# Moving the update-gate sigmoid behind the candidate tanh in unsplit GRU blocks, and renumbering the `s_z_in` waits for the split ones

A Trainium2 kernel in raw Bass, reviewed for correctness before it was run.

## The reference

~~~python
import numpy as np
import jax
import jax.numpy as jnp
def _softmax(x, axis=-1):
    return jax.nn.softmax(x, axis=axis)
def _gelu(x):
    return jax.nn.gelu(x, approximate=True)
def _silu(x):
    return jax.nn.silu(x)
def _sigmoid(x):
    return jax.nn.sigmoid(x)
def _layernorm(x, axis=-1, eps=1e-05):
    m = jnp.mean(x, axis=axis, keepdims=True)
    v = jnp.var(x, axis=axis, keepdims=True)
    return (x - m) / jnp.sqrt(v + eps)
def _scatter_add(tgt, idx, src, axis=0):
    return tgt.at[idx].add(src)
def _segment_sum(src, seg, n):
    return jax.ops.segment_sum(src, seg, n)
kernel_name = 'mk_rec_standalone_d1_rec_r8_c4306e'
def setup_inputs(seed: int=0):
    np.random.seed(seed)
    _w = jnp.asarray
    def _rec_inputs():
        import jax
        import jax.numpy as jnp
        _rk = jax.random.key(seed)
        r_input_ids = jnp.stack([jax.random.randint(jax.random.fold_in(jax.random.fold_in(_rk, 1), 0), (2048,), 106, 99921, jnp.int32), jax.random.randint(jax.random.fold_in(jax.random.fold_in(_rk, 1), 1), (2048,), 89, 99959, jnp.int32), jax.random.randint(jax.random.fold_in(jax.random.fold_in(_rk, 1), 2), (2048,), 2, 99940, jnp.int32), jax.random.randint(jax.random.fold_in(jax.random.fold_in(_rk, 1), 3), (2048,), 316, 99943, jnp.int32), jax.random.randint(jax.random.fold_in(jax.random.fold_in(_rk, 1), 4), (2048,), 169, 99593, jnp.int32), jax.random.randint(jax.random.fold_in(jax.random.fold_in(_rk, 1), 5), (2048,), 329, 99969, jnp.int32), jax.random.randint(jax.random.fold_in(jax.random.fold_in(_rk, 1), 6), (2048,), 114, 12496, jnp.int32), jax.random.randint(jax.random.fold_in(jax.random.fold_in(_rk, 1), 7), (2048,), 50, 99981, jnp.int32), jax.random.randint(jax.random.fold_in(jax.random.fold_in(_rk, 1), 8), (2048,), 92, 99987, jnp.int32), jax.random.randint(jax.random.fold_in(jax.random.fold_in(_rk, 1), 9), (2048,), 300, 99932, jnp.int32), jax.random.randint(jax.random.fold_in(jax.random.fold_in(_rk, 1), 10), (2048,), 24, 99983, jnp.int32), jax.random.randint(jax.random.fold_in(jax.random.fold_in(_rk, 1), 11), (2048,), 217, 99967, jnp.int32), jax.random.randint(jax.random.fold_in(jax.random.fold_in(_rk, 1), 12), (2048,), 96, 99965, jnp.int32), jax.random.randint(jax.random.fold_in(jax.random.fold_in(_rk, 1), 13), (2048,), 27, 99951, jnp.int32), jax.random.randint(jax.random.fold_in(jax.random.fold_in(_rk, 1), 14), (2048,), 333, 99890, jnp.int32), jax.random.randint(jax.random.fold_in(jax.random.fold_in(_rk, 1), 15), (2048,), 233, 99819, jnp.int32), jax.random.randint(jax.random.fold_in(jax.random.fold_in(_rk, 1), 16), (2048,), 104, 99995, jnp.int32), jax.random.randint(jax.random.fold_in(jax.random.fold_in(_rk, 1), 17), (2048,), 49, 99405, jnp.int32), jax.random.randint(jax.random.fold_in(jax.random.fold_in(_rk, 1), 18), (2048,), 173, 99990, jnp.int32), jax.random.randint(jax.random.fold_in(jax.random.fold_in(_rk, 1), 19), (2048,), 68, 99908, jnp.int32), jax.random.randint(jax.random.fold_in(jax.random.fold_in(_rk, 1), 20), (2048,), 58, 12490, jnp.int32), jax.random.randint(jax.random.fold_in(jax.random.fold_in(_rk, 1), 21), (2048,), 25, 99874, jnp.int32), jax.random.randint(jax.random.fold_in(jax.random.fold_in(_rk, 1), 22), (2048,), 14, 99866, jnp.int32), jax.random.randint(jax.random.fold_in(jax.random.fold_in(_rk, 1), 23), (2048,), 97, 99829, jnp.int32), jax.random.randint(jax.random.fold_in(jax.random.fold_in(_rk, 1), 24), (2048,), 185, 99903, jnp.int32), jax.random.randint(jax.random.fold_in(jax.random.fold_in(_rk, 1), 25), (2048,), 142, 99974, jnp.int32), jax.random.randint(jax.random.fold_in(jax.random.fold_in(_rk, 1), 26), (2048,), 64, 99770, jnp.int32), jax.random.randint(jax.random.fold_in(jax.random.fold_in(_rk, 1), 27), (2048,), 32, 99905, jnp.int32), jax.random.randint(jax.random.fold_in(jax.random.fold_in(_rk, 1), 28), (2048,), 89, 12462, jnp.int32), jax.random.randint(jax.random.fold_in(jax.random.fold_in(_rk, 1), 29), (2048,), 35, 99994, jnp.int32), jax.random.randint(jax.random.fold_in(jax.random.fold_in(_rk, 1), 30), (2048,), 203, 99911, jnp.int32), jax.random.randint(jax.random.fold_in(jax.random.fold_in(_rk, 1), 31), (2048,), 3, 99940, jnp.int32), jax.random.randint(jax.random.fold_in(jax.random.fold_in(_rk, 1), 32), (2048,), 15, 99969, jnp.int32), jax.random.randint(jax.random.fold_in(jax.random.fold_in(_rk, 1), 33), (2048,), 565, 99947, jnp.int32), jax.random.randint(jax.random.fold_in(jax.random.fold_in(_rk, 1), 34), (2048,), 221, 99937, jnp.int32), jax.random.randint(jax.random.fold_in(jax.random.fold_in(_rk, 1), 35), (2048,), 48, 99687, jnp.int32), jax.random.randint(jax.random.fold_in(jax.random.fold_in(_rk, 1), 36), (2048,), 85, 99979, jnp.int32), jax.random.randint(jax.random.fold_in(jax.random.fold_in(_rk, 1), 37), (2048,), 12, 12454, jnp.int32), jax.random.randint(jax.random.fold_in(jax.random.fold_in(_rk, 1), 38), (2048,), 37, 12499, jnp.int32), jax.random.randint(jax.random.fold_in(jax.random.fold_in(_rk, 1), 39), (2048,), 113, 99917, jnp.int32), jax.random.randint(jax.random.fold_in(jax.random.fold_in(_rk, 1), 40), (2048,), 6, 12492, jnp.int32), jax.random.randint(jax.random.fold_in(jax.random.fold_in(_rk, 1), 41), (2048,), 81, 99796, jnp.int32), jax.random.randint(jax.random.fold_in(jax.random.fold_in(_rk, 1), 42), (2048,), 37, 99799, jnp.int32), jax.random.randint(jax.random.fold_in(jax.random.fold_in(_rk, 1), 43), (2048,), 18, 99979, jnp.int32), jax.random.randint(jax.random.fold_in(jax.random.fold_in(_rk, 1), 44), (2048,), 146, 99921, jnp.int32), jax.random.randint(jax.random.fold_in(jax.random.fold_in(_rk, 1), 45), (2048,), 19, 12498, jnp.int32), jax.random.randint(jax.random.fold_in(jax.random.fold_in(_rk, 1), 46), (2048,), 67, 99859, jnp.int32), jax.random.randint(jax.random.fold_in(jax.random.fold_in(_rk, 1), 47), (2048,), 88, 12486, jnp.int32), jax.random.randint(jax.random.fold_in(jax.random.fold_in(_rk, 1), 48), (2048,), 199, 99913, jnp.int32), jax.random.randint(jax.random.fold_in(jax.random.fold_in(_rk, 1), 49), (2048,), 60, 99900, jnp.int32)], axis=1)
        r_input_mask = jax.random.randint(jax.random.fold_in(_rk, 2), (2048, 50), 1, 2, jnp.int32)
        return (r_input_ids, r_input_mask)
    r_input_ids, r_input_mask = _rec_inputs()
    def _L0_rec_setup():
        import jax, jax.numpy as jnp
        import numpy as np
        V = 12500
        H = 128
        B = 1024
        T = 50
        def _gru_scan(x, kernel, rec_kernel, bias):
            b_i, b_r = (bias[0], bias[1])
            xp = jnp.einsum('bth,hk->btk', x, kernel) + b_i
            def step(h, xt):
                rec = h @ rec_kernel + b_r
                xz, xr, xh = jnp.split(xt, 3, axis=-1)
                rz, rr, rh = jnp.split(rec, 3, axis=-1)
                z = jax.nn.sigmoid(xz + rz)
                r = jax.nn.sigmoid(xr + rr)
                hh = jnp.tanh(xh + r * rh)
                h_new = z * h + (1.0 - z) * hh
                return (h_new, h_new)
            h0 = jnp.zeros((x.shape[0], rec_kernel.shape[0]), dtype=x.dtype)
            _, hs = jax.lax.scan(step, h0, jnp.swapaxes(xp, 0, 1))
            return jnp.swapaxes(hs, 0, 1)
        key = jax.random.key(seed)
        k1, k2, k3, k4 = jax.random.split(key, 4)
        input_ids = jax.random.randint(k1, (B, T), 0, V + 1, dtype=jnp.int64)
        input_mask = jnp.ones((B, T), dtype=jnp.int64)
        emb_table = jax.random.normal(k2, (V + 1, H), dtype=jnp.float32) * 0.05
        gru_kernel = jax.random.normal(k3, (H, 3 * H), dtype=jnp.float32) * 0.05
        gru_rec_kernel = jax.random.normal(k4, (H, 3 * H), dtype=jnp.float32) * 0.05
        gru_bias = jnp.zeros((2, 3 * H), dtype=jnp.float32)
        return {'input_ids': input_ids, 'input_mask': input_mask, 'emb_table': emb_table, 'gru_kernel': gru_kernel, 'gru_rec_kernel': gru_rec_kernel, 'gru_bias': gru_bias}
    _L0_rec_all = _L0_rec_setup()
    _L0_rec_in = {k: v for k, v in _L0_rec_all.items() if k in ('emb_table', 'gru_kernel', 'gru_rec_kernel', 'gru_bias')}
    del _L0_rec_all
    return {'r_input_ids': r_input_ids, 'r_input_mask': r_input_mask, 'L0_rec_emb_table': _L0_rec_in['emb_table'], 'L0_rec_gru_kernel': _L0_rec_in['gru_kernel'], 'L0_rec_gru_rec_kernel': _L0_rec_in['gru_rec_kernel'], 'L0_rec_gru_bias': _L0_rec_in['gru_bias']}
def reference(r_input_ids, r_input_mask, L0_rec_emb_table, L0_rec_gru_kernel, L0_rec_gru_rec_kernel, L0_rec_gru_bias):
    import jax
    import jax.numpy as jnp
    def _L0_rec_ref(input_ids, input_mask, emb_table, gru_kernel, gru_rec_kernel, gru_bias):
        import jax, jax.numpy as jnp
        import numpy as np
        V = 12500
        H = 128
        B = 1024
        T = 50
        def _gru_scan(x, kernel, rec_kernel, bias):
            b_i, b_r = (bias[0], bias[1])
            xp = jnp.einsum('bth,hk->btk', x, kernel) + b_i
            def step(h, xt):
                rec = h @ rec_kernel + b_r
                xz, xr, xh = jnp.split(xt, 3, axis=-1)
                rz, rr, rh = jnp.split(rec, 3, axis=-1)
                z = jax.nn.sigmoid(xz + rz)
                r = jax.nn.sigmoid(xr + rr)
                hh = jnp.tanh(xh + r * rh)
                h_new = z * h + (1.0 - z) * hh
                return (h_new, h_new)
            h0 = jnp.zeros((x.shape[0], rec_kernel.shape[0]), dtype=x.dtype)
            _, hs = jax.lax.scan(step, h0, jnp.swapaxes(xp, 0, 1))
            return jnp.swapaxes(hs, 0, 1)
        x = emb_table[input_ids]
        hs = _gru_scan(x, gru_kernel, gru_rec_kernel, gru_bias)
        lengths = jnp.sum(input_mask, axis=1).astype(jnp.int32)
        last = jnp.take_along_axis(hs, (lengths - 1)[:, None, None], axis=1)[:, 0]
        logits = last @ emb_table.T
        return logits
    y = _L0_rec_ref(r_input_ids, r_input_mask, L0_rec_emb_table, L0_rec_gru_kernel, L0_rec_gru_rec_kernel, L0_rec_gru_bias)
    return y
_drawn_inputs = setup_inputs
def setup_inputs(seed=0):
    import zlib
    import numpy as np
    out = dict(_drawn_inputs(seed))
    spreads = {'L0_rec_gru_bias': (0.0, 0.1)}
    factors = {}
    for name, (base, spread) in spreads.items():
        noise = np.random.default_rng([zlib.crc32(name.encode()), seed]).standard_normal(out[name].shape)
        drawn = base * np.exp(spread * noise) if base else spread * noise
        out[name] = jnp.asarray(drawn.astype(out[name].dtype))
    for name, factor in factors.items():
        out[name] = (out[name] * factor).astype(out[name].dtype)
    return out
~~~

## The kernel before

This version passed the check below.

~~~python
from contextlib import ExitStack
from dataclasses import dataclass
import concourse.bass as bass
from concourse import mybir
F32 = mybir.dt.float32
F32R = mybir.dt.float32r
I32 = mybir.dt.int32
U32 = mybir.dt.uint32
ALU = mybir.AluOpType
ACT = mybir.ActivationFunctionType
AX = mybir.AxisListType
P = 128
LANE = 512
HALF = LANE // 2
LANES = 4
CHUNK = 512
BANK = 512
BIG = 1.0e30
HUGE = 3.0e38
COPIES = 128
@dataclass
class Block:
    lane: int
    c0: int
    width: int
    t: int
    prev: int
    slots: list
    uses: list
    freed: int
    split: bool = False
    parts: int = 0
    vocab: int = -1
    front: range = range(0)
    behind: range = range(0)
    early: bool = False
    joint: bool = False
    rec: int = 0
@dataclass
class Pair:
    tile: int
    v0: int
    width: int
    parts: int
def schedule(T):
    lanes = [(lane, 0, LANE) for lane in range(LANES)]
    a, b = (3, 0, HALF), (3, HALF, HALF)
    order = [lanes[0], lanes[1]] * T + [lanes[2], a, lanes[2], b] * (T // 2) + [a, b] * (T - T // 2)
    def units(g):
        if g < 2 * T:
            return 0, 0, False
        return (1, 1, False) if order[g][2] == LANE else (2, 0, True)
    return order, 2 * T, units, [range(0, 4), range(4, 6), range(6, 8)]
def plan(T, chunks):
    order, split_from, units, groups = schedule(T)
    RING = 8
    taken = [0] * (2 * LANES)
    latest = [-1] * (2 * LANES)
    filled, user = [0] * RING, [-1] * RING
    blocks, place = [], 0
    for g, (lane, c0, width) in enumerate(order):
        halves = range(2 * lane + c0 // HALF, 2 * lane + (c0 + width) // HALF)
        t = taken[halves[0]]
        assert all(taken[h] == t for h in halves)
        slots = [(place + i) % RING for i in range(len(halves))]
        place += len(halves)
        freed = max(user[s] for s in slots)
        for s in slots:
            filled[s] += 1
            user[s] = g
        blocks.append(Block(lane, c0, width, t, max(latest[h] for h in halves), slots, [filled[s] for s in slots], freed))
        blocks[g].split = g >= split_from and t > 0
        for h in halves:
            taken[h] += 1
            latest[h] = g
    assert all(n == T for n in taken)
    follower, parts = [None] * (2 * LANES), 0
    wanted = [False] * len(blocks)
    for g in reversed(range(len(blocks))):
        b = blocks[g]
        for h in range(2 * b.lane + b.c0 // HALF, 2 * b.lane + (b.c0 + b.width) // HALF):
            if follower[h] is None or blocks[follower[h]].split:
                wanted[g] = True
            follower[h] = g
    for g, b in enumerate(blocks):
        if wanted[g]:
            parts += 1
            b.parts = parts
    for i in range(len(chunks)):
        blocks[4 * i].vocab = i
    unit = 0
    for g, b in enumerate(blocks):
        front, behind, b.early = units(g)
        b.front, b.behind = range(unit, unit + front), range(unit + front, unit + front + behind)
        unit += front + behind
        b.joint = not b.split
        b.rec = (blocks[g - 1].rec if g > 0 else 0) + (1 if b.joint else 2)
    assert unit % 2 == 0
    pairs = []
    for group in groups:
        for i, (v0, width) in enumerate(chunks):
            for h in group:
                parts = blocks[latest[h]].parts if i == 0 else 0
                for b in blocks:
                    if 2 * len(pairs) in (*b.front, *b.behind):
                        assert blocks.index(b) > max(latest[h], 4 * len(chunks) - 4)
                pairs.append(Pair(2 * h, v0, width, parts))
    assert len(pairs) == 2 * LANES * len(chunks)
    return blocks, pairs, unit // 2
def gru_logits(nc, ids, mask, emb, w_in, w_rec, bias, out):
    B, T = ids.shape
    V, H = emb.shape
    G = 3 * H
    NT = B // P
    TPL = LANE // P
    SETS = 2
    FULL = V // CHUNK
    REST = V - FULL * CHUNK
    TPC = CHUNK // P
    VP = V + V % 2
    SLOTS = 4
    STORES = 4
    PUTS = 4
    UPP = 2
    WHOLE = [(j, P) for j in range(TPC)]
    RAGGED = [(j, min(P, REST - j * P)) for j in range((REST + P - 1) // P)]
    CHUNKS = [(FULL * CHUNK, REST)] + [(c * CHUNK, CHUNK) for c in range(FULL)]
    FREEZE = V + COPIES
    assert H == P and B == LANES * LANE and len(RAGGED) == 2
    blocks, pairs, BESIDE = plan(T, CHUNKS)
    table = nc.dram_tensor("gate_table", [FREEZE + 1, G], F32).ap()
    out_v = out.rearrange("(p n) v -> p n v", n=NT)
    with ExitStack() as ctx:
        def sb(name, shape, dt=F32):
            return ctx.enter_context(nc.sbuf_tensor(name, shape, dt))
        def psum(name, shape):
            return ctx.enter_context(nc.psum_tensor(name, shape, F32))
        def sem(name):
            return ctx.enter_context(nc.semaphore(name))
        ident = sb("ident", [P, P], F32R)
        w_in_sb = sb("w_in_sb", [P, G])
        w_in_hi = sb("w_in_hi", [P, G], F32R)
        w_in_lo = sb("w_in_lo", [P, G], F32R)
        w_rec_sb = sb("w_rec_sb", [P, G])
        w_rec_hi = sb("w_rec_hi", [P, G], F32R)
        w_rec_lo = sb("w_rec_lo", [P, G], F32R)
        bias_sb = sb("bias_sb", [P, 2, 3])
        zr_bias = sb("zr_bias", [P, 2])
        warm = sb("warm", [P, SETS])
        nan_row = sb("nan_row", [P, NT])
        index = sb("index", [P, NT, T], U32)
        gathered = sb("gathered", [P, STORES, TPC, G], F32R)
        state = sb("state", [P, LANES, LANE])
        state_hi = sb("state_hi", [P, LANES, LANE], F32R)
        state_lo = sb("state_lo", [P, LANES, LANE], F32R)
        table_rows = sb("table_rows", [P, STORES, TPC, G])
        emb_rows = sb("emb_rows", [P, SLOTS, TPC, H])
        embT_hi = sb("embT_hi", [P, VP], F32R)
        embT_lo = sb("embT_lo", [P, VP], F32R)
        logits = sb("logits", [P, PUTS * UPP, CHUNK])
        length = sb("length", [P, NT])
        last = sb("last", [P, NT])
        wrap = sb("wrap", [P, NT])
        bad = sb("bad", [P, NT])
        copy_int = sb("copy_int", [P, 1], I32)
        copy_f = sb("copy_f", [P, 1])
        steps_sb = table_rows[:].rearrange("p k n g -> p (k n g)")[:, 0:3 * SETS * LANE].rearrange("p (a b c) -> p a b c", a=3, b=SETS)
        r_sb, cand, kept = steps_sb[:, 0], steps_sb[:, 1], steps_sb[:, 2]
        rowsT_hi = state_hi[:, 2:4]
        rowsT_lo = state_lo[:, 2:4]
        freeze_row = state[0:1, 2, 0:G]
        scratch = logits[:].rearrange("p n v -> p (n v)")
        ids_sb = scratch[:, 0:NT * T].bitcast(I32)
        mask_sb = scratch[:, NT * T:2 * NT * T].bitcast(I32)
        row_f = scratch[:, 2 * NT * T:3 * NT * T]
        flag_f = scratch[:, 3 * NT * T:4 * NT * T]
        t_int = scratch[:, 4 * NT * T:(4 * NT + 1) * T].bitcast(I32)
        t_f32 = scratch[:, (4 * NT + 1) * T:(4 * NT + 2) * T]
        z_ps = psum("z_ps", [P, SETS, BANK])
        r_ps = psum("r_ps", [P, SETS, BANK])
        c_ps = psum("c_ps", [P, SETS, BANK])
        x_ps = psum("x_ps", [P, 2, CHUNK])
        s_ids = sem("s_ids")
        s_w_in = sem("s_w_in")
        s_small = sem("s_small")
        s_zeroed = sem("s_zeroed")
        s_ident = sem("s_ident")
        s_iota = sem("s_iota")
        s_bias = sem("s_bias")
        s_w_in_parts = sem("s_w_in_parts")
        s_w_rec_parts = sem("s_w_rec_parts")
        s_math = sem("s_math")
        s_freeze_row = sem("s_freeze_row")
        s_freeze_out = sem("s_freeze_out")
        s_copies = sem("s_copies")
        s_emb = [sem(f"s_emb{s}") for s in range(SLOTS)]
        s_rowsT_ps = sem("s_rowsT_ps")
        s_rowsT_hi = sem("s_rowsT_hi")
        s_rowsT_lo = sem("s_rowsT_lo")
        s_proj = sem("s_proj")
        s_proj_dve = sem("s_proj_dve")
        s_proj_act = sem("s_proj_act")
        s_table = [sem(f"s_table{k}") for k in range(STORES)]
        s_gather = [sem(f"s_gather{s}") for s in range(2 * STORES)]
        s_turned = sem("s_turned")
        s_rec = sem("s_rec")
        s_z_in = sem("s_z_in")
        s_r = sem("s_r")
        s_z = sem("s_z")
        s_scaled = sem("s_scaled")
        s_cand = sem("s_cand")
        s_kept = sem("s_kept")
        s_new = sem("s_new")
        s_start = sem("s_start")
        s_state = sem("s_state")
        s_state_hi = sem("s_state_hi")
        s_state_lo = sem("s_state_lo")
        s_rows = sem("s_rows")
        s_rowsT = sem("s_rowsT")
        s_hi = sem("s_hi")
        s_lo = sem("s_lo")
        s_unit = sem("s_unit")
        s_copied = [sem(f"s_copied{j}") for j in range(UPP)]
        s_out = [sem(f"s_out{p}") for p in range(PUTS)]
        def tiles_at(i):
            return RAGGED if i == 0 else WHOLE
        def width_at(i):
            return CHUNKS[i][1]
        def rows_at(rows, i):
            return rows[bass.ds(CHUNKS[i][0], CHUNK), :].rearrange("(p n) h -> p n h", n=TPC)
        def ragged_rows(j, m):
            return slice(FULL * CHUNK + j * P, FULL * CHUNK + j * P + m)
        def tiles_made(i):
            before = 0 if i == 0 else len(RAGGED) + TPC * (i - 1)
            return before, before // 2
        def stores_of(k, i):
            return len(range(k, i, STORES)) + (len(RAGGED) - 1 if k == 0 and i > 0 else 0)
        def tile_rows(slot, n):
            return gathered[:, slot // 2, 2 * (slot % 2) + n]
        def tiles_of(b):
            first = b.lane * TPL + b.c0 // P
            return [(n, b.slots[n // 2], n % 2, first + n) for n in range(b.width // P)]
        def chunk_rows(i):
            return emb[bass.ds(CHUNKS[i][0], CHUNK), :].rearrange("(n p) h -> p n h", p=P)
        block = ctx.enter_context(nc.Block())
        @block.sync
        def _(sp):
            sp.dma_start(w_in_sb[:], w_in).then_inc(s_w_in, 16)
            def load_rows(i):
                s = i % SLOTS
                if i == 0:
                    for j, m in RAGGED:
                        sp.dma_start(emb_rows[0:m, 0, j, :], emb[ragged_rows(j, m), :]).then_inc(s_emb[0], 16)
                else:
                    sp.dma_start(emb_rows[:, s], rows_at(emb, i)).then_inc(s_emb[s], 16)
            def store_rows(i):
                k = i % STORES
                sp.wait_ge(s_proj_dve, tiles_made(i + 1)[1])
                sp.wait_ge(s_proj_act, tiles_made(i + 1)[1])
                if i > 0:
                    sp.dma_start(rows_at(table, i), table_rows[:, k]).then_inc(s_table[k], 16)
                    return
                for j, m in RAGGED:
                    sp.dma_start(table[ragged_rows(j, m), :], table_rows[0:m, 0, j, :]).then_inc(s_table[0], 16)
                j, m = RAGGED[-1]
                last_row = table_rows[m - 1:m, 0, j, :].rearrange("p (a g) -> p a g", a=1)
                sp.dma_start(table[V:V + COPIES, :].rearrange("(a n) g -> a n g", a=1),
                             last_row.to_broadcast([1, COPIES, G])).then_inc(s_copies, 16)
            for i in range(SLOTS):
                load_rows(i)
            sp.dma_start(ids_sb, ids.rearrange("(p n) t -> p (n t)", n=NT)).then_inc(s_ids, 16)
            sp.dma_start(mask_sb, mask.rearrange("(p n) t -> p (n t)", n=NT)).then_inc(s_ids, 16)
            sp.dma_start(w_rec_sb[:], w_rec).then_inc(s_small, 16)
            with nc.allow_non_contiguous_dma(reason="768 words of bias, once"):
                for k in range(2):
                    sp.dma_start(bias_sb[:, k, :], bias[k].rearrange("(g p) -> p g", p=P)).then_inc(s_small, 16)
            sp.wait_ge(s_freeze_row, 2)
            sp.dma_start(table[FREEZE:FREEZE + 1, :], freeze_row).then_inc(s_freeze_out, 16)
            for i in range(len(CHUNKS)):
                if i + SLOTS < len(CHUNKS):
                    sp.wait_ge(s_rowsT_ps, i + 1)
                    load_rows(i + SLOTS)
                store_rows(i)
            sp.wait_ge(s_rowsT_ps, len(CHUNKS))
            for j, m in RAGGED:
                sp.dma_start(emb_rows[0:m, 0, j, :], emb[ragged_rows(j, m), :]).then_inc(s_rows, 16)
            for i in range(1, len(CHUNKS)):
                sp.wait_ge(s_rowsT, i)
                sp.dma_start(emb_rows[:, 0], chunk_rows(i)).then_inc(s_rows, 16)
            for u, pair in enumerate(pairs):
                p = u % PUTS
                for j in range(UPP):
                    sp.wait_ge(s_copied[j], u + 1)
                sp.dma_start(out_v[:, pair.tile:pair.tile + UPP, bass.ds(pair.v0, pair.width)],
                             logits[:, p * UPP:(p + 1) * UPP, 0:pair.width]).then_inc(s_out[p], 16)
            for p in range(PUTS):
                sp.wait_ge(s_out[p], 16 * len(range(p, len(pairs), PUTS)))
        @block.gpsimd
        def _(pool):
            nc.gpsimd.memset(ident[:].bitcast(F32), 0.0).then_inc(s_zeroed, 1)
            nc.gpsimd.iota(t_int, pattern=[[1, T]], base=0, channel_multiplier=0).then_inc(s_iota, 1)
            nc.gpsimd.iota(copy_int[:], pattern=[[0, 1]], base=1, channel_multiplier=1).then_inc(s_iota, 1)
            pool.wait_ge(s_zeroed, 1)
            nc.gpsimd.affine_select(out=ident[:], in_=ident[:].bitcast(F32), compare_op=ALU.not_equal, fill=1.0, base=0,
                                    pattern=[[-1, P]], channel_multiplier=1).then_inc(s_ident, 1)
            if VP > V:
                nc.gpsimd.memset(embT_hi[:, V:VP].bitcast(F32), 0.0)
                nc.gpsimd.memset(embT_lo[:, V:VP].bitcast(F32), 0.0)
            for lane in range(2):
                nc.gpsimd.memset(state[:, lane], 0.0).then_inc(s_start, 1)
            for k in range(STORES):
                pool.wait_ge(s_table[k], 16 * stores_of(k, len(CHUNKS)))
            pool.wait_ge(s_freeze_out, 16)
            pool.wait_ge(s_copies, 16)
            pool.wait_ge(s_math, MATH_STEPS)
            for b in blocks:
                for i, slot, n, tile in tiles_of(b):
                    if b.freed >= 0:
                        if i == 0:
                            pool.wait_ge(s_turned, b.freed + 1)
                        elif i < 3:
                            pool.wait_ge(s_rec, blocks[b.freed + 1].rec if i == 2 else blocks[b.freed].rec + 1)
                        else:
                            pool.wait_ge(s_z_in, b.freed + 2)
                    nc.gpsimd.indirect_dma_start(
                        tile_rows(slot, n).bitcast(F32), None, table,
                        bass.IndirectOffsetOnAxis(ap=index[:, tile, b.t:b.t + 1], axis=0)).then_inc(s_gather[slot], 16)
        @block.tensor
        def _(pe):
            pe.wait_ge(s_ident, 1)
            def turn_rows(bank, slot, tiles):
                for j, m in tiles:
                    turned = nc.tensor.transpose(x_ps[:, bank, j * P:j * P + m], emb_rows[0:m, slot, j, :],
                                                 ident[0:m, 0:m].bitcast(F32))
                return turned
            def transpose_rows(i):
                pe.wait_ge(s_emb[i % SLOTS], 16 * (len(range(i % SLOTS, i + 1, SLOTS)) + (i % SLOTS == 0) * (len(RAGGED) - 1)))
                if i >= 2:
                    pe.wait_ge(s_rowsT_lo, i - 1)
                turn_rows(i % 2, i % SLOTS, tiles_at(i)).then_inc(s_rowsT_ps, 1)
            def project(i):
                pe.wait_ge(s_rowsT_lo, i + 1)
                for j, m in tiles_at(i):
                    if i > 0 and j < len(tiles_at(i - 1)):
                        pe.wait_ge((s_proj_dve, s_proj_act)[j % 2], tiles_made(i - 1)[1] + j // 2 + 1)
                    bank = (z_ps, r_ps)[j // 2][0:m, j % 2, 0:G]
                    high = rowsT_hi[:, i % 2, j * P:j * P + m]
                    low = rowsT_lo[:, i % 2, j * P:j * P + m]
                    nc.tensor.matmul(bank, high, w_in_hi[:], start=True, stop=False)
                    nc.tensor.matmul(bank, high, w_in_lo[:], start=False, stop=False)
                    nc.tensor.matmul(bank, low, w_in_hi[:], start=False, stop=True).then_inc(s_proj, 1)
            transpose_rows(0)
            transpose_rows(1)
            pe.wait_ge(s_w_in_parts, 2)
            for i in range(len(CHUNKS)):
                project(i)
                if i + 2 < len(CHUNKS):
                    transpose_rows(i + 2)
            pe.wait_ge(s_small, 16 * 3)
            pe.wait_ge(s_w_rec_parts, 2)
            pe.wait_ge(s_proj_dve, tiles_made(len(CHUNKS))[1])
            pe.wait_ge(s_proj_act, tiles_made(len(CHUNKS))[1])
            def add_rows(bank, b, gate, first):
                for n, slot, k, _ in tiles_of(b):
                    turned = nc.tensor.matmul(bank[:, n * P:(n + 1) * P].bitcast(F32R),
                                              tile_rows(slot, k)[:, gate * H:(gate + 1) * H],
                                              ident[:], is_transpose=True, start=(first and n == 0), stop=True,
                                              skip_group_check=True)
                return turned
            def add_state(bank, h, gate, first):
                return nc.tensor.matmul(bank, w_rec_sb[:, gate * H:(gate + 1) * H], h, start=first, stop=True,
                                        skip_group_check=True)
            def add_high(bank, high, gate, first):
                cols = slice(gate * H, (gate + 1) * H)
                nc.tensor.matmul(bank, w_rec_hi[:, cols], high, start=first, stop=True, skip_group_check=True)
                return nc.tensor.matmul(bank, w_rec_lo[:, cols], high, start=False, stop=True, skip_group_check=True)
            def add_low(bank, low, gate):
                return nc.tensor.matmul(bank, w_rec_hi[:, gate * H:(gate + 1) * H], low, start=False, stop=True,
                                        skip_group_check=True)
            def vocabulary(i):
                pe.wait_ge(s_rows, 16 * (len(RAGGED) + i))
                if i > 0:
                    pe.wait_ge(s_lo, i)
                turn_rows(0, 0, tiles_at(i)).then_inc(s_rowsT, 1)
            def unit(pair, j, bank):
                even = pair.width + pair.width % 2
                lane, n = (pair.tile + j) // TPL, (pair.tile + j) % TPL
                high = state_hi[:, lane, n * P:(n + 1) * P]
                low = state_lo[:, lane, n * P:(n + 1) * P]
                nc.tensor.matmul(bank[:, 0:even], high, embT_hi[:, bass.ds(pair.v0, even)], start=True, stop=False)
                nc.tensor.matmul(bank[:, 0:even], high, embT_lo[:, bass.ds(pair.v0, even)], start=False, stop=False)
                nc.tensor.matmul(bank[:, 0:even], low, embT_hi[:, bass.ds(pair.v0, even)],
                                 start=False, stop=True).then_inc(s_unit, 1)
            def unit_beside(w):
                u, j = w // UPP, w % UPP
                pair = pairs[u]
                if u == 0:
                    pe.wait_ge(s_lo, len(CHUNKS))
                else:
                    pe.wait_ge(s_copied[j], u)
                if pair.parts and j == 0:
                    pe.wait_ge(s_state_lo, pair.parts)
                unit(pair, j, x_ps[:, j])
            def step(g, b):
                h, high, low = (s[:, b.lane, b.c0:b.c0 + b.width] for s in (state, state_hi, state_lo))
                z_bank, r_bank, c_bank = (t[:, g % SETS, 0:b.width] for t in (z_ps, r_ps, c_ps))
                for slot, use in zip(b.slots, b.uses):
                    pe.wait_ge(s_gather[slot], 16 * 2 * use)
                pe.wait_ge(s_z, g + 1)
                add_rows(r_bank, b, 1, True)
                if b.t == 0:
                    pe.wait_ge(s_start, 2 if b.lane < 2 else 4)
                if g >= SETS:
                    pe.wait_ge(s_state, max(b.prev, g - SETS) + 1)
                if not b.split:
                    add_state(c_bank, h, 2, True)
                    add_state(r_bank, h, 1, False).then_inc(s_rec, 1)
                    add_rows(z_bank, b, 0, True)
                    add_state(z_bank, h, 0, False).then_inc(s_z_in, 1)
                else:
                    pe.wait_ge(s_state_hi, blocks[b.prev].parts)
                    add_high(r_bank, high, 1, False)
                    add_high(c_bank, high, 2, True)
                    pe.wait_ge(s_state_lo, blocks[b.prev].parts)
                    add_low(r_bank, low, 1).then_inc(s_rec, 1)
                    add_low(c_bank, low, 2).then_inc(s_rec, 1)
                    add_rows(z_bank, b, 0, True)
                    add_high(z_bank, high, 0, False)
                    add_low(z_bank, low, 0).then_inc(s_z_in, 1)
                if b.vocab >= 0:
                    vocabulary(b.vocab)
                for w in b.front:
                    unit_beside(w)
                pe.wait_ge(s_scaled, g + 1)
                add_rows(c_bank, b, 2, False).then_inc(s_turned, 1)
                for w in b.behind:
                    unit_beside(w)
            for g, b in enumerate(blocks):
                step(g, b)
            for u in range(BESIDE, len(pairs)):
                i, pair = u - BESIDE, pairs[u]
                for j in range(UPP):
                    if i != 1:
                        pe.wait_ge(s_copied[j], u if i == 0 else u - 1)
                    if i == 1 and j == 0:
                        pe.wait_ge(s_state, len(blocks))
                    if pair.parts and j == 0:
                        pe.wait_ge(s_state_lo, pair.parts)
                    unit(pair, j, (x_ps, z_ps)[i % 2][:, j])
        @block.scalar
        def _(act):
            def table_high(i):
                act.wait_ge(s_rowsT_ps, i + 1)
                if i >= 2:
                    act.wait_ge(s_proj, tiles_made(i - 1)[0])
                nc.scalar.copy(rowsT_hi[:, i % 2, 0:width_at(i)], x_ps[:, i % 2, 0:width_at(i)]).then_inc(s_rowsT_hi, 1)
            def table_tiles(i):
                for j, m in tiles_at(i)[1::2]:
                    act.wait_ge(s_proj, tiles_made(i)[0] + j + 1)
                    if i >= STORES and j == 1:
                        act.wait_ge(s_table[i % STORES], 16 * stores_of(i % STORES, i))
                        if i == STORES:
                            act.wait_ge(s_copies, 16)
                    nc.scalar.copy(table_rows[0:m, i % STORES, j, :], (z_ps, r_ps)[j // 2][0:m, 1, 0:G]).then_inc(s_proj_act, 1)
            table_high(0)
            for i in range(len(CHUNKS)):
                if i + 1 < len(CHUNKS):
                    table_high(i + 1)
                table_tiles(i)
            act.wait_ge(s_bias, 1)
            for b in range(SETS):
                nc.scalar.activation(warm[:, b:b + 1], zr_bias[:, b:b + 1], ACT.Sigmoid).then_inc(s_z, 1)
            def high_part(i):
                v0, width = CHUNKS[i]
                act.wait_ge(s_rowsT, i + 1)
                nc.scalar.copy(embT_hi[:, bass.ds(v0, width)], x_ps[:, 0, 0:width]).then_inc(s_hi, 1)
            def copy_unit(u, j, bank):
                pair, p = pairs[u], u % PUTS
                act.wait_ge(s_unit, UPP * u + j + 1)
                if u >= PUTS:
                    act.wait_ge(s_out[p], 16 * (u // PUTS))
                nc.scalar.activation(logits[:, p * UPP + j, 0:pair.width], bank[:, 0:pair.width], ACT.Identity,
                                     bias=nan_row[:, pair.tile + j:pair.tile + j + 1]).then_inc(s_copied[j], 1)
            def gate(g, b):
                r, new = r_sb[:, g % SETS, 0:b.width], cand[:, g % SETS, 0:b.width]
                r_bank, z_bank, c_bank = (t[:, g % SETS, 0:b.width] for t in (r_ps, z_ps, c_ps))
                act.wait_ge(s_rec, b.rec if b.joint else b.rec - 1)
                nc.scalar.activation(r, r_bank, ACT.Sigmoid, bias=zr_bias[:, 1:2]).then_inc(s_r, 1)
                act.wait_ge(s_z_in, g + 1)
                nc.scalar.activation(z_bank, z_bank, ACT.Sigmoid, bias=zr_bias[:, 0:1]).then_inc(s_z, 1)
                if b.vocab >= 0:
                    high_part(b.vocab)
                if b.early:
                    for w in b.front:
                        copy_unit(w // UPP, w % UPP, x_ps[:, w % UPP])
                act.wait_ge(s_turned, g + 1)
                nc.scalar.activation(new, c_bank, ACT.Tanh, bias=bias_sb[:, 0, 2:3]).then_inc(s_cand, 1)
                for w in (*(() if b.early else b.front), *b.behind):
                    copy_unit(w // UPP, w % UPP, x_ps[:, w % UPP])
            for g, b in enumerate(blocks):
                gate(g, b)
            for u in range(BESIDE, len(pairs)):
                copy_unit(u, 0, (x_ps, z_ps)[(u - BESIDE) % 2][:, 0])
        @block.vector
        def _(dve):
            nc.vector.memset(freeze_row[:, 0:H], BIG).then_inc(s_freeze_row, 1)
            nc.vector.memset(freeze_row[:, H:G], 0.0).then_inc(s_freeze_row, 1)
            def split(high, low, whole, s_parts):
                nc.vector.tensor_copy(high, whole).then_inc(s_parts, 1)
                dve.wait_ge(s_parts, 1)
                nc.vector.tensor_tensor(low, whole, high.bitcast(F32), ALU.subtract).then_inc(s_parts, 1)
            dve.wait_ge(s_w_in, 16)
            split(w_in_hi[:], w_in_lo[:], w_in_sb[:], s_w_in_parts)
            def table_low(i):
                dve.wait_ge(s_rowsT_hi, i + 1)
                k, width = i % 2, width_at(i)
                nc.vector.tensor_tensor(rowsT_lo[:, k, 0:width], x_ps[:, k, 0:width], rowsT_hi[:, k, 0:width].bitcast(F32),
                                        ALU.subtract).then_inc(s_rowsT_lo, 1)
            def table_tiles(i):
                for j, m in tiles_at(i)[0::2]:
                    dve.wait_ge(s_proj, tiles_made(i)[0] + j + 1)
                    if i >= STORES and j == 0:
                        dve.wait_ge(s_table[i % STORES], 16 * stores_of(i % STORES, i))
                        if i == STORES:
                            dve.wait_ge(s_copies, 16)
                    nc.vector.tensor_copy(table_rows[0:m, i % STORES, j, :], (z_ps, r_ps)[j // 2][0:m, 0, 0:G]).then_inc(s_proj_dve, 1)
            def weights():
                dve.wait_ge(s_small, 16 * 3)
                nc.vector.tensor_tensor(zr_bias[:], bias_sb[:, 0, 0:2], bias_sb[:, 1, 0:2], ALU.add).then_inc(s_bias, 1)
                split(w_rec_hi[:], w_rec_lo[:], w_rec_sb[:], s_w_rec_parts)
            steps = [0]
            def chained(ins):
                steps[0] += 1
                ins.then_inc(s_math, 1)
                dve.wait_ge(s_math, steps[0])
            def last_positions():
                dve.wait_ge(s_ids, 32)
                dve.wait_ge(s_iota, 2)
                chained(nc.vector.tensor_copy(copy_f[:], copy_int[:]))
                chained(nc.vector.tensor_reduce(length[:], mask_sb.rearrange("p (n t) -> p n t", t=T), AX.X, ALU.add))
                chained(nc.vector.tensor_scalar(length[:], length[:], -1.0, None, ALU.add))
                chained(nc.vector.tensor_scalar(wrap[:], length[:], 0.0, float(T), ALU.is_lt, ALU.mult))
                chained(nc.vector.tensor_tensor(last[:], length[:], wrap[:], ALU.add))
            def nan_rows():
                chained(nc.vector.tensor_scalar(bad[:], last[:], 0.0, None, ALU.is_lt))
                chained(nc.vector.tensor_scalar(wrap[:], last[:], float(T - 1), None, ALU.is_gt))
                chained(nc.vector.tensor_tensor(bad[:], bad[:], wrap[:], ALU.add))
                chained(nc.vector.tensor_scalar(bad[:], bad[:], HUGE, HUGE, ALU.mult, ALU.mult))
                chained(nc.vector.tensor_tensor(nan_row[:], bad[:], bad[:], ALU.subtract))
            def token_rows():
                chained(nc.vector.tensor_copy(row_f, ids_sb))
                chained(nc.vector.tensor_scalar(flag_f, row_f, 0.0, float(V), ALU.is_lt, ALU.mult))
                chained(nc.vector.tensor_tensor(row_f, row_f, flag_f, ALU.add))
                chained(nc.vector.tensor_scalar(flag_f, row_f, float(V - 1), copy_f[:, 0:1], ALU.is_gt, ALU.mult))
                chained(nc.vector.tensor_scalar(row_f, row_f, 0.0, float(V - 1), ALU.max, ALU.min))
                chained(nc.vector.tensor_tensor(row_f, row_f, flag_f, ALU.add))
            def behind_last():
                chained(nc.vector.tensor_copy(t_f32, t_int))
                chained(nc.vector.tensor_tensor(flag_f.rearrange("p (n t) -> p n t", t=T),
                                        t_f32.rearrange("p (a t) -> p a t", a=1).to_broadcast([P, NT, T]),
                                        last[:].rearrange("p (n a) -> p n a", a=1).to_broadcast([P, NT, T]), ALU.is_gt))
                chained(nc.vector.scalar_tensor_tensor(out=index[:].rearrange("p n t -> p (n t)"), in0=flag_f,
                                                       scalar=float(FREEZE), in1=row_f, op0=ALU.mult, op1=ALU.max))
            between = {1: weights, 2: last_positions, 3: nan_rows, 5: token_rows, 7: behind_last}
            table_low(0)
            for i in range(len(CHUNKS)):
                if i + 1 < len(CHUNKS):
                    table_low(i + 1)
                table_tiles(i)
                if i in between:
                    between[i]()
            assert steps[0] == MATH_STEPS
            def state_parts(g, b):
                h, high, low = (s[:, b.lane, b.c0:b.c0 + b.width] for s in (state, state_hi, state_lo))
                dve.wait_ge(s_state, g + 1)
                nc.vector.tensor_copy(high, h).then_inc(s_state_hi, 1)
                dve.wait_ge(s_state_hi, b.parts)
                nc.vector.tensor_tensor(low, h, high.bitcast(F32), ALU.subtract).then_inc(s_state_lo, 1)
            def low_part(i):
                v0, width = CHUNKS[i]
                dve.wait_ge(s_hi, i + 1)
                nc.vector.tensor_tensor(embT_lo[:, bass.ds(v0, width)], x_ps[:, 0, 0:width],
                                        embT_hi[:, bass.ds(v0, width)].bitcast(F32), ALU.subtract).then_inc(s_lo, 1)
            def update(g, b):
                h = state[:, b.lane, b.c0:b.c0 + b.width]
                z, r, new, kept_b, c_bank = (t[:, g % SETS, 0:b.width] for t in (z_ps, r_sb, cand, kept, c_ps))
                dve.wait_ge(s_rec, b.rec)
                dve.wait_ge(s_r, g + 1)
                nc.vector.scalar_tensor_tensor(out=c_bank, in0=c_bank, scalar=bias_sb[:, 1, 2:3], in1=r,
                                               op0=ALU.add, op1=ALU.mult).then_inc(s_scaled, 1)
                if g > 0 and blocks[g - 1].parts:
                    state_parts(g - 1, blocks[g - 1])
                dve.wait_ge(s_z, g + 1 + SETS)
                nc.vector.tensor_tensor(kept_b, z, h, ALU.mult).then_inc(s_kept, 1)
                if b.vocab >= 0:
                    low_part(b.vocab)
                dve.wait_ge(s_cand, g + 1)
                nc.vector.scalar_tensor_tensor(out=c_bank, in0=z, scalar=-1.0, in1=new, op0=ALU.add, op1=ALU.mult).then_inc(s_new, 1)
                dve.wait_ge(s_kept, g + 1)
                dve.wait_ge(s_new, g + 1)
                nc.vector.tensor_tensor(h, kept_b, c_bank, ALU.subtract).then_inc(s_state, 1)
            for g, b in enumerate(blocks):
                update(g, b)
                if g == 3:
                    for lane in range(2, 4):
                        nc.vector.memset(state[:, lane], 0.0).then_inc(s_start, 1)
            state_parts(len(blocks) - 1, blocks[-1])
            for u in range(BESIDE, len(pairs)):
                pair, p = pairs[u], u % PUTS
                dve.wait_ge(s_unit, UPP * u + 2)
                if u >= PUTS:
                    dve.wait_ge(s_out[p], 16 * (u // PUTS))
                nc.vector.tensor_scalar(logits[:, p * UPP + 1, 0:pair.width], (x_ps, z_ps)[(u - BESIDE) % 2][:, 1, 0:pair.width],
                                        nan_row[:, pair.tile + 1:pair.tile + 2], None, ALU.add).then_inc(s_copied[1], 1)
MATH_STEPS = 5 + 5 + 6 + 3
_INS = ['r_input_ids', 'r_input_mask', 'L0_rec_emb_table', 'L0_rec_gru_kernel', 'L0_rec_gru_rec_kernel',
        'L0_rec_gru_bias']
def kernel(**inputs):
    import numpy as _np
    import concourse.bacc as _bacc
    from concourse import mybir as _mybir
    from concourse.bass_utils import run_bass_kernel_spmd as _run
    nc = _bacc.Bacc("TRN2", target_bir_lowering=False, num_devices=1)
    arrays, args = {}, []
    for name in _INS:
        a = _np.ascontiguousarray(inputs[name])
        arrays[f"in_{name}_dram"] = a
        args.append(nc.dram_tensor(f"in_{name}_dram", a.shape, _mybir.dt.from_np(a.dtype), kind="ExternalInput").ap())
    shape = (inputs['r_input_ids'].shape[0], inputs['L0_rec_emb_table'].shape[0])
    args.append(nc.dram_tensor("out_0_dram", shape, F32, kind="ExternalOutput").ap())
    gru_logits(nc, *args)
    r = _run(nc, [arrays], core_ids=[0])
    return r.results[0]["out_0_dram"]
~~~

## The change

In blocks whose recurrent product is one plain matmul (`joint`), the candidate tanh is on the critical path and the update gate z is needed only afterwards. The change therefore runs the tanh first and the z sigmoid right behind it. The `s_turned` wait taken before the tanh already covers the z matmuls, which precede it in TensorE's order, so joint blocks stop signalling `s_z_in`. Split blocks keep the old order and their `s_z_in` counts are rebased by `JOINT`, the number of joint blocks. The gather queue's pacing wait is adapted in the same way.

~~~diff
--- before.py
+++ after.py
@@ -127,8 +127,9 @@
     CHUNKS = [(FULL * CHUNK, REST)] + [(c * CHUNK, CHUNK) for c in range(FULL)]
     FREEZE = V + COPIES
     assert H == P and B == LANES * LANE and len(RAGGED) == 2
     blocks, pairs, BESIDE = plan(T, CHUNKS)
+    JOINT = sum(b.joint for b in blocks)
     table = nc.dram_tensor("gate_table", [FREEZE + 1, G], F32).ap()
     out_v = out.rearrange("(p n) v -> p n v", n=NT)
     with ExitStack() as ctx:
         def sb(name, shape, dt=F32):
@@ -319,10 +320,10 @@
                         if i == 0:
                             pool.wait_ge(s_turned, b.freed + 1)
                         elif i < 3:
                             pool.wait_ge(s_rec, blocks[b.freed + 1].rec if i == 2 else blocks[b.freed].rec + 1)
-                        else:
-                            pool.wait_ge(s_z_in, b.freed + 2)
+                        elif not blocks[b.freed + 1].joint:
+                            pool.wait_ge(s_z_in, b.freed + 2 - JOINT)
                     nc.gpsimd.indirect_dma_start(
                         tile_rows(slot, n).bitcast(F32), None, table,
                         bass.IndirectOffsetOnAxis(ap=index[:, tile, b.t:b.t + 1], axis=0)).then_inc(s_gather[slot], 16)
         @block.tensor
@@ -415,9 +416,9 @@
                 if not b.split:
                     add_state(c_bank, h, 2, True)
                     add_state(r_bank, h, 1, False).then_inc(s_rec, 1)
                     add_rows(z_bank, b, 0, True)
-                    add_state(z_bank, h, 0, False).then_inc(s_z_in, 1)
+                    add_state(z_bank, h, 0, False)
                 else:
                     pe.wait_ge(s_state_hi, blocks[b.prev].parts)
                     add_high(r_bank, high, 1, False)
                     add_high(c_bank, high, 2, True)
@@ -485,17 +486,20 @@
                 r, new = r_sb[:, g % SETS, 0:b.width], cand[:, g % SETS, 0:b.width]
                 r_bank, z_bank, c_bank = (t[:, g % SETS, 0:b.width] for t in (r_ps, z_ps, c_ps))
                 act.wait_ge(s_rec, b.rec if b.joint else b.rec - 1)
                 nc.scalar.activation(r, r_bank, ACT.Sigmoid, bias=zr_bias[:, 1:2]).then_inc(s_r, 1)
-                act.wait_ge(s_z_in, g + 1)
-                nc.scalar.activation(z_bank, z_bank, ACT.Sigmoid, bias=zr_bias[:, 0:1]).then_inc(s_z, 1)
-                if b.vocab >= 0:
-                    high_part(b.vocab)
+                if not b.joint:
+                    act.wait_ge(s_z_in, g + 1 - JOINT)
+                    nc.scalar.activation(z_bank, z_bank, ACT.Sigmoid, bias=zr_bias[:, 0:1]).then_inc(s_z, 1)
                 if b.early:
                     for w in b.front:
                         copy_unit(w // UPP, w % UPP, x_ps[:, w % UPP])
                 act.wait_ge(s_turned, g + 1)
                 nc.scalar.activation(new, c_bank, ACT.Tanh, bias=bias_sb[:, 0, 2:3]).then_inc(s_cand, 1)
+                if b.joint:
+                    nc.scalar.activation(z_bank, z_bank, ACT.Sigmoid, bias=zr_bias[:, 0:1]).then_inc(s_z, 1)
+                if b.vocab >= 0:
+                    high_part(b.vocab)
                 for w in (*(() if b.early else b.front), *b.behind):
                     copy_unit(w // UPP, w % UPP, x_ps[:, w % UPP])
             for g, b in enumerate(blocks):
                 gate(g, b)
~~~

## The check

The check is the build for the chip, then a run in the instruction-level simulator with its race detector on. The run must end, and the outputs must be finite and agree with the reference within bounds. The ways it can end:

A. it passes
B. a data race: two accesses to the same memory (SBUF, PSUM or DRAM) that nothing orders, a PSUM bank conflict among them
C. a semaphore race: a wait that different increments can meet, or an increment or clear that is not ordered with a wait and can change what the wait sees
D. deadlock or hang: instructions wait on each other for ever, whether the build finds the cycle, the simulator stops, or the run times out
E. NaN or inf turns up in an output or on the way
F. wrong values: finite, but they differ from the reference by more than the check allows
G. a read of memory that was never written or still holds another tile's data, or an access out of bounds
H. the build refuses the kernel: no space, an operand or instruction that the hardware rules do not allow, or a check of the builder such as low-precision accumulation
I. the chip stops the program with an error

## The review, before the run

**Joint blocks, z bank.** TensorE writes z with `add_rows(z_bank, b, 0, True)` and `add_state(z_bank, h, 0, False)`. Later in the same step it issues `add_rows(c_bank, b, 2, False).then_inc(s_turned, 1)`. ScalarE takes `act.wait_ge(s_turned, g + 1)` before the tanh and the moved sigmoid. Matmuls complete in program order (the Trainium skill, "TensorE: Matmul & The Clock Gate"), so the increment covers z. The old code leaned on the same rule for `c_bank` under `s_rec`. Safe.

**Reuse of the z, r and c banks.** Step g waits `s_z >= g + 1` (z of g-2 done) before writing `r_bank`. It waits `s_state >= max(b.prev, g - SETS) + 1` before the c and z banks. VectorE's update of g-2 follows its `s_z` and `s_cand` waits. Safe, as are `r_sb` and `cand`.

**Deadlock from the new order.** z of g now needs `s_turned`, which needs `s_scaled`. VectorE issues the scaling before `dve.wait_ge(s_z, g + 1 + SETS)`, so there is no cycle. `high_part` moved behind z. VectorE's `low_part` waits for `s_hi` before `s_cand`, and ScalarE needs nothing from VectorE in between. TensorE's next `vocabulary` waits on `s_lo`. Early units at 101 and 103 are issued before TensorE's `s_scaled` wait. Safe.

**Gather pacing.** Slot reuse is protected by the i == 0 wait, `pool.wait_ge(s_turned, b.freed + 1)`, with `freed` the latest user of any of the slots. The i == 3 wait only paces, so skipping it is harmless. It becomes a wait for 0 at block 106 (slots 1 and 2, freed = 101, 103 - 103), which is also harmless.

**The rebased count.** This is the least trusted place: `act.wait_ge(s_z_in, g + 1 - JOINT)`. It is right only if every joint block precedes the split block g. With T = 50:

- Blocks 0 to 99 are lanes 0 and 1, all joint.
- Block 100 is lane 2, t = 0: joint.
- Block 101 is half a, t = 0: joint.
- Block 102 is lane 2, t = 1: `g >= split_from and t > 0`, so split.
- Block 103 is half b, t = 0: joint.
- From 104 on, every block is split.

So JOINT = 103, and one joint block comes after the first split block.

At g = 104 the wait is 2. Blocks 102 and 104 have signalled by then, so it is correct, and every later block is correct too. At g = 102 the wait is 102 + 1 - 103 = 0, although block 102's own signal is the first increment. A wait for 0 passes at once.

**What remains at g = 102.** ScalarE's other wait is `s_rec >= b.rec - 1`, that is 103 (rec is 102 at block 101 and 104 at block 102). `add_low(r_bank, low, 1)` raises it. After that, TensorE still has `add_low(c_bank, low, 2)`, four z transposes, two high products and one low product to issue.

ScalarE does the r sigmoid, then reads and overwrites `z_ps[:, 0, 0:512]` in place. Nothing orders this against TensorE's z writes. `s_turned` for block 102 is awaited only afterwards, by the tanh. VectorE's `s_z` wait orders it behind ScalarE, not ScalarE behind TensorE.

This is an unordered TensorE write and ScalarE read/write on one PSUM bank and the same partitions, which a race detector must report. On the chip it is the collision case of the skill page "PSUM — Partial Sum Buffer". Without a detector, lane 2 would get a wrong z at t = 1, because the sigmoid would see block 100's gate or a partial sum.

**Other classes.** A wait for 0 should build. The bank has been written before, so this is not an uninitialised read. No wait exceeds the available increments. Numerics, shapes and operand placement are unchanged.

Chances: A 3%, B 89%, C 2%, D 1%, E 0.5%, F 3%, G 0.5%, H 0.5%, I 0.5%.

Forecast: B

## The result

The version failed with a data race.

~~~text
PsumBankConflict: PSUM bank conflict (core 0): Activation READ(z_ps) and the earlier PE WRITE(z_ps) both use PSUM bank 0, partitions 0-31, and nothing orders them: the earlier instruction is PE instruction #2043 and engine Activation is only synchronized with PE instructions through #2035. Two engines may not access one 2048-byte PSUM bank within the same 32-partition quadrant at the same time, reads included and whether or not their bytes overlap (here partitions 0-127 on PE and 0-127 on Activation): the bank is one single-ported RAM per partition and the hardware does not arbitrate. On trn2 the NEFF runs to completion and NRT reports TRAINIUM_NC_ERROR_TYPE_PSUM_COLLISION (NRT_EXEC_COMPLETED_WITH_ERR, code 1004), a colliding read can return corrupted data and a colliding Activation or DVE write is mostly dropped; measured for every pairing of a PE write, an Activation read or write and a DVE read or write in one block, clean across quadrants and across banks. Order the two with a semaphore wait, or put them on different banks. (neuron-cc's scheduler fences such pairs, in a pass concourse does not run; Tile serializes the accesses to each PSUM bank.)
Prior Instruction I-6733 :  PE Matmult out=[dt.float32@z_ps_set:[[1024, 128], [1, 512]]] in=[dt.float32r@state_lo_set+1024:[[2048, 128], [1, 512]], dt.float32r@w_rec_hi_set:[[384, 128], [1, 128]]] start_tensor_calc=False stop_tensor_calc=True tile_size=(128, 128) tile_position=(0, 0)  update:S[s_z_in]++1
Current Instruction I-12513 : ACT Activation wait:S[s_z_in]>=0 out=[dt.float32@z_ps_set:[[1024, 128], [1, 512]]] in=[dt.float32@z_ps_set:[[1024, 128], [1, 512]], dt.float32@zr_bias_set:[[2, 128], [1, 1]], 1, 0] func=ActivationFunctionType.Sigmoid  update:S[s_z]++1
~~~

## The repair

A later version passed the same check. Against the failing version:

~~~diff
--- before.py
+++ after.py
@@ -36,6 +36,7 @@
     early: bool = False
     joint: bool = False
     rec: int = 0
+    alone: int = 0
 @dataclass
 class Pair:
     tile: int
@@ -95,6 +96,7 @@
         unit += front + behind
         b.joint = not b.split
         b.rec = (blocks[g - 1].rec if g > 0 else 0) + (1 if b.joint else 2)
+        b.alone = (blocks[g - 1].alone if g > 0 else 0) + (not b.joint)
     assert unit % 2 == 0
     pairs = []
     for group in groups:
@@ -128,7 +130,6 @@
     FREEZE = V + COPIES
     assert H == P and B == LANES * LANE and len(RAGGED) == 2
     blocks, pairs, BESIDE = plan(T, CHUNKS)
-    JOINT = sum(b.joint for b in blocks)
     table = nc.dram_tensor("gate_table", [FREEZE + 1, G], F32).ap()
     out_v = out.rearrange("(p n) v -> p n v", n=NT)
     with ExitStack() as ctx:
@@ -322,7 +323,7 @@
                         elif i < 3:
                             pool.wait_ge(s_rec, blocks[b.freed + 1].rec if i == 2 else blocks[b.freed].rec + 1)
                         elif not blocks[b.freed + 1].joint:
-                            pool.wait_ge(s_z_in, b.freed + 2 - JOINT)
+                            pool.wait_ge(s_z_in, blocks[b.freed + 1].alone)
                     nc.gpsimd.indirect_dma_start(
                         tile_rows(slot, n).bitcast(F32), None, table,
                         bass.IndirectOffsetOnAxis(ap=index[:, tile, b.t:b.t + 1], axis=0)).then_inc(s_gather[slot], 16)
@@ -488,7 +489,7 @@
                 act.wait_ge(s_rec, b.rec if b.joint else b.rec - 1)
                 nc.scalar.activation(r, r_bank, ACT.Sigmoid, bias=zr_bias[:, 1:2]).then_inc(s_r, 1)
                 if not b.joint:
-                    act.wait_ge(s_z_in, g + 1 - JOINT)
+                    act.wait_ge(s_z_in, b.alone)
                     nc.scalar.activation(z_bank, z_bank, ACT.Sigmoid, bias=zr_bias[:, 0:1]).then_inc(s_z, 1)
                 if b.early:
                     for w in b.front:
~~~

## Which parts matter

Each of these was run through the same check:

- only the part of the repair at lines 39 to 39 (from `@dataclass`) of the failing version: failed with a data race, as before
- only the part of the repair at lines 98 to 98 (from `assert unit % 2 == 0`) of the failing version: failed with a data race, as before
- the repair without its part at lines 39 to 39 (from `@dataclass`) of the failing version: passed the check
- the repair without its part at lines 98 to 98 (from `assert unit % 2 == 0`) of the failing version: failed with a data race, as before
- the repair without its part at lines 131 to 131 (from `JOINT = sum(b.joint for b in blocks)`) of the failing version: passed the check

## Why

**The fault.** The version takes `add_state(z_bank, h, 0, False)` off `s_z_in` in joint blocks, so only split blocks raise that semaphore. Split block `g` then waits with `act.wait_ge(s_z_in, g + 1 - JOINT)`, where `JOINT = sum(b.joint for b in blocks)` counts the joint blocks of the whole schedule. The correct number to subtract is the count of joint blocks before `g`. For a given `g` the two agree only if no joint block follows `g`.

**The arithmetic.** With T = 50, blocks 0 to 99 are lanes 0 and 1, all joint. Block 100 is lane 2 at t = 0 and block 101 is the first half of lane 3 at t = 0, both joint. Block 102 is lane 2 at t = 1 and split. Block 103 is the second half of lane 3 at t = 0, hence joint. Every later block is split, so `JOINT` is 103.

Block 102 therefore waits for 102 + 1 - 103 = 0, while its own increment is the first. Block 104 waits for 2, which is right, and every later block is right too. Only one trip of ScalarE's wait is wrong.

**The tool's message.** The Activation carries `wait:S[s_z_in]>=0`, which this formula gives only at block 102. The matmul reads `state_lo_set+1024`, which is lane 2, and carries `update:S[s_z_in]++1`. It is the `add_low(z_bank, low, 0)` of that block.

The instruction numbers fit as well. ScalarE's last tie to TensorE is `s_rec >= b.rec - 1` = 103, raised by `add_low(r_bank, low, 1)`. After it come one `add_low` on `c_bank`, four transposes into `z_bank`, two products of `add_high` and one `add_low` on `z_bank`. Those are eight instructions, which matches the step from #2035 to #2043.

By reading, VectorE's `nc.vector.tensor_tensor(kept_b, z, h, ALU.mult)` in that block was loose too, because its `s_z` wait leads only to the unordered sigmoid. The tool did not report it.

**The repair.** The line `b.alone = (blocks[g - 1].alone if g > 0 else 0) + (not b.joint)` counts the split blocks up to and including `g`, and `act.wait_ge(s_z_in, b.alone)` uses that count. Block 102 now waits for 1, which only its own increment can provide. From block 104 on, the values equal the old ones. This is a cure: ScalarE now waits for the z matmuls themselves.

The runs show that the counting line is necessary, since the repair without it still races. With `alone` left at its default 0, the waits are empty. The counting line alone also races, because nothing then uses the count.

The field `alone: int = 0` is not needed, because the assignment in `plan` creates the attribute. Deleting `JOINT` is tidying. The repair passed without the one and, in another run, without the other.

The two changed waits were not run separately. By reading, the cure is ScalarE's wait, the one named in the message. The gather queue's `pool.wait_ge(s_z_in, blocks[b.freed + 1].alone)` changes one value, from 0 to 1 at block 106. Slot reuse there is already covered by `pool.wait_ge(s_turned, b.freed + 1)`. That this second wait could have stayed as it was is not run.

## On a chip

Yes, it can do harm: the missing order is real, and the Trainium skill's page "PSUM — Partial Sum Buffer" says that a TensorE write meeting a ScalarE access in one bank and quadrant raises an error, corrupts reads and mostly drops the ScalarE write. By the code, even without an overlap in the same cycle the sigmoid could take the z bank before lane 2's sum for t = 1 is complete. No chip run is shown, so how often the timing would expose it is open.

## The review in hindsight

The forecast was right, both in the letter and in the place. The deciding step was to test the condition behind the rebased count, "It is right only if every joint block precedes the split block g", against the actual order of blocks. Listing blocks 100 to 104 showed joint block 103 behind split block 102, hence a wait for 0.

The second step was to ask what else ordered ScalarE at that block. The review found only `s_rec` at 103 and listed the TensorE instructions still to come. The tool's #2035 and #2043 bear out that list.

The review also judged the gather queue's wait for 0 at block 106 harmless. The race report does not involve that wait, but no run isolates it. No flaw that bears on the forecast is visible. That lane 2 "would get a wrong z at t = 1" without a detector says more than the code shows: it depends on timing, which no run settles.

## What to carry to other kernels

When some iterations stop raising a semaphore, each remaining wait must subtract only the silent iterations that come before the iteration it awaits, not their total over the whole schedule. Count the increments in program order, as the repaired kernel does per block, and list the blocks around the point where one kind gives way to the other. Treat a wait that evaluates to 0 as no wait at all, and look for what else orders the two engines on that PSUM bank.
